# A change to a kernel

A Trainium2 kernel in raw Bass. Each change is traced through the code before it is run; then its result is given, and at the end why.

## The inputs

From the reference program:

~~~python
kernel_name = 'mk_seq_postln_d1_jaxref_r8_d0f9a2'
_drawn_inputs = setup_inputs
def setup_inputs(seed: int=0):
    np.random.seed(seed)
    _w = jnp.asarray
    def _L0_attn_setup():
        import jax, jax.numpy as jnp
        import numpy as np
        B, K, D = (8, 256, 128)
        INNER = 2 * D
        EPS = 1e-05
        def _silu(x):
            return x * jax.nn.sigmoid(x)
        key = jax.random.key(seed)
        k0, k1, k2, k3 = jax.random.split(key, 4)
        s_in = 1.0 / np.sqrt(D)
        s_inner = 1.0 / np.sqrt(INNER)
        return {'x': jax.random.normal(k0, (B, K, D), dtype=jnp.float32), 'w_norm': jnp.ones((D,), dtype=jnp.float32), 'W_in': (jax.random.normal(k1, (2 * INNER, D)) * s_in).astype(jnp.float32), 'W_dt': (jax.random.normal(k2, (INNER, INNER)) * s_inner).astype(jnp.float32), 'b_dt': jnp.zeros((INNER,), dtype=jnp.float32), 'W_out': (jax.random.normal(k3, (D, INNER)) * s_inner).astype(jnp.float32)}
    _L0_attn_in = _L0_attn_setup()
    def _L0_ffn_setup():
        import jax, jax.numpy as jnp
        import numpy as np
        def _binarize(w):
            alpha = jax.lax.stop_gradient(jnp.mean(jnp.abs(w), axis=1, keepdims=True))
            bw = alpha * jnp.sign(w)
            return w + jax.lax.stop_gradient(bw - w)
        key = jax.random.key(seed)
        k1, k2, k3, k4, k5 = jax.random.split(key, 5)
        D, H = (128, 512)
        x = jax.random.normal(k1, (64, 196, D), dtype=jnp.float32)
        w1 = jax.random.normal(k2, (H, D), dtype=jnp.float32) * 0.02
        b1 = jax.random.normal(k3, (H,), dtype=jnp.float32) * 0.02
        w2 = jax.random.normal(k4, (D, H), dtype=jnp.float32) * 0.02
        b2 = jax.random.normal(k5, (D,), dtype=jnp.float32) * 0.02
        return {'x': x, 'w1': w1, 'b1': b1, 'w2': w2, 'b2': b2}
    _L0_ffn_in = _L0_ffn_setup()
    _d = {'L0_attn_x': _L0_attn_in['x'], 'L0_attn_w_norm': _L0_attn_in['w_norm'], 'L0_attn_W_in': _L0_attn_in['W_in'], 'L0_attn_W_dt': _L0_attn_in['W_dt'], 'L0_attn_b_dt': _L0_attn_in['b_dt'], 'L0_attn_W_out': _L0_attn_in['W_out'], 'L0_ffn_w1': _L0_ffn_in['w1'], 'L0_ffn_b1': _L0_ffn_in['b1'], 'L0_ffn_w2': _L0_ffn_in['w2'], 'L0_ffn_b2': _L0_ffn_in['b2']}
    _x0 = _d['L0_attn_x']
    _d['L0_attn_x'] = jax.random.normal(jax.random.fold_in(jax.random.key(seed), 1), (8, 256, 128), dtype=_x0.dtype)
    del _x0
    return _d
def setup_inputs(seed=0):
    import zlib
    import numpy as np
    out = dict(_drawn_inputs(seed))
    spreads = {'L0_attn_w_norm': (1.0, 0.2), 'L0_attn_b_dt': (0.0, 0.8)}
    factors = {'L0_ffn_b1': 8.0, 'L0_ffn_b2': 2.785}
    for name, (base, spread) in spreads.items():
        noise = np.random.default_rng([zlib.crc32(name.encode()), seed]).standard_normal(out[name].shape)
        drawn = base * np.exp(spread * noise) if base else spread * noise
        out[name] = jnp.asarray(drawn.astype(out[name].dtype))
    for name, factor in factors.items():
        out[name] = (out[name] * factor).astype(out[name].dtype)
    return out
~~~

## The kernel

This version passes the check below.

~~~python
from contextlib import ExitStack
import concourse.bass as bass
from concourse import mybir
ALU = mybir.AluOpType
ACT = mybir.ActivationFunctionType
AX_X = mybir.AxisListType.X
F32 = mybir.dt.float32
F32R = mybir.dt.float32r
P = 128
RMS_EPS = 1e-5
LN_EPS = 1e-5
def gated_scan_then_binary_ffn(nc, x, w_norm, W_inT, W_dtT, b_dt, W_outT, w1T, b1, w2T, b2, out):
    TOK, D = x.shape
    INNER = W_dtT.shape[0]
    H = w1T.shape[1]
    SEQ = 256
    GT = 512
    G = TOK // GT
    J = GT // P
    B = GT // SEQ
    C = INNER // P
    HC = H // P
    assert D == P and GT % SEQ == 0 and TOK % GT == 0
    steps = [("u", 0), ("z", 0), ("u", 1), ("l", 0), ("z", 1), ("u", 2), ("l", 1), ("z", 2), ("u", 3), ("z", 3),
             ("l", 2), ("l", 3), ("h", 0), ("h", 1), ("h", 2), ("h", 3)]
    nth = {}
    for kind, g in steps:
        for c in range(HC if kind == "h" else C):
            nth[kind, g, c] = len(nth)
    BANKS = 5
    WARM = 40
    rows_order = [("s", 0), ("s", 1), ("s", 2), ("s", 3), ("y", 0), ("y", 1), ("y", 2), ("y", 3)]
    def rows_count(kind, g):
        return J * (rows_order.index((kind, g)) + 1)
    with ExitStack() as ctx:
        def sb(name, shape, dt=F32):
            return ctx.enter_context(nc.sbuf_tensor(name, shape, dt))
        def ps(name, shape):
            return ctx.enter_context(nc.psum_tensor(name, shape, F32))
        def sem(name):
            return ctx.enter_context(nc.semaphore(name))
        wnorm_sb = sb("wnorm_sb", [P, 1])
        win_sb = sb("win_sb", [P, 2 * INNER])
        win_hi = sb("win_hi", [P, 2 * INNER], F32R)
        win_lo = sb("win_lo", [P, 2 * INNER], F32R)
        wdt_sb = sb("wdt_sb", [P, C, INNER])
        wout_sb = sb("wout_sb", [P, C, D])
        bdt_sb = sb("bdt_sb", [P, C])
        w1T_sb = sb("w1T_sb", [P, H])
        sign1 = sb("sign1", [P, H], F32R)
        abs1 = sb("abs1", [P, H])
        alpha1 = sb("alpha1", [P, HC])
        b1_sb = sb("b1_sb", [P, HC])
        w2T_sb = sb("w2T_sb", [P, HC, D])
        sign2 = sb("sign2", [P, HC, D])
        abs2 = sb("abs2", [P, HC, D])
        bw2T = sb("bw2T", [P, HC, D])
        b2_sb = sb("b2_sb", [P, D])
        ident = sb("ident", [P, P])
        ones = sb("ones", [P, P])
        minus_half = sb("minus_half", [P, J])
        x_sb = sb("x_sb", [P, G, J, D])
        square = sb("square", [P, 2, D])
        sumsq = sb("sumsq", [P, G, J])
        meansq = sb("meansq", [P, G, J])
        rms_inv = sb("rms_inv", [P, G, J])
        xs = sb("xs", [P, 2, J, D])
        hT_hi = sb("hT_hi", [P, 2, GT], F32R)
        hT_lo = sb("hT_lo", [P, 2, GT], F32R)
        u = sb("u", [P, G, C, GT])
        z = sb("z", [P, G, C, GT])
        lam = sb("lam", [P, 2, C, GT])
        s = sb("s", [P, 2, C, GT])
        gated = sb("gated", [P, 2, C, J, P])
        v1 = sb("v1", [P, 2, J, D])
        stats = sb("stats", [P, 2, J, 6])
        mv1 = sb("mv1", [P, G, J, 2])
        vare1 = sb("vare1", [P, G, J])
        rstd1 = sb("rstd1", [P, G, J])
        x1 = sb("x1", [P, G, J, D])
        x1b = sb("x1b", [P, 2, J, D])
        x1T_hi = sb("x1T_hi", [P, 2, GT], F32R)
        x1T_lo = sb("x1T_lo", [P, 2, GT], F32R)
        hid = sb("hid", [P, 2, HC, GT])
        v2 = sb("v2", [P, 2, J, D])
        mv2 = sb("mv2", [P, G, J, 2])
        vare2 = sb("vare2", [P, G, J])
        rstd2 = sb("rstd2", [P, G, J])
        y = sb("y", [P, G, J, D])
        turn = ps("turn", [P, GT])
        rows = [ps(f"rows{i}", [P, J, D]) for i in range(2)]
        wide = [ps(f"wide{i}", [P, GT]) for i in range(BANKS)]
        x_in = [sem(f"x_in{g}") for g in range(G)]
        wnorm_in, win_in, wdt_in, wout_in, bdt_in = (
            sem(n) for n in ("wnorm_in", "win_in", "wdt_in", "wout_in", "bdt_in"))
        w1T_in, b1_in, w2T_in, b2_in = (sem(n) for n in ("w1T_in", "b1_in", "w2T_in", "b2_in"))
        zeroed = sem("zeroed")
        ident_ready = sem("ident_ready")
        power_ready = sem("power_ready")
        ones_ready = sem("ones_ready")
        winhi_ready = sem("winhi_ready")
        winlo_ready = sem("winlo_ready")
        sumsq_ready = sem("sumsq_ready")
        rms_ready = sem("rms_ready")
        xs_ready = sem("xs_ready")
        xT_ready = sem("xT_ready")
        hThi_ready = sem("hThi_ready")
        hTlo_ready = sem("hTlo_ready")
        chunk_ready = sem("chunk_ready")
        chunk_taken = sem("chunk_taken")
        drive_ready = sem("drive_ready")
        scan_done = sem("scan_done")
        gated_ready = sem("gated_ready")
        rows_ready = sem("rows_ready")
        rows_taken = sem("rows_taken")
        stats_done = sem("stats_done")
        var1_ready = sem("var1_ready")
        vare_ready = sem("vare_ready")
        rstd1_ready = sem("rstd1_ready")
        x1_ready = sem("x1_ready")
        x1b_ready = sem("x1b_ready")
        x1T_ready = sem("x1T_ready")
        x1hi_ready = sem("x1hi_ready")
        x1lo_ready = sem("x1lo_ready")
        sign1_ready = sem("sign1_ready")
        sign2_ready = sem("sign2_ready")
        abs_ready = sem("abs_ready")
        sums_ready = sem("sums_ready")
        alpha1_ready = sem("alpha1_ready")
        bw2_ready = sem("bw2_ready")
        var2_ready = sem("var2_ready")
        rstd2_ready = sem("rstd2_ready")
        y_ready = sem("y_ready")
        stored = sem("stored")
        block = ctx.enter_context(nc.Block())
        x_dram = x.rearrange("(g p j) d -> g p j d", p=P, j=J)
        out_dram = out.rearrange("(g p j) d -> g p j d", p=P, j=J)
        @block.sync
        def _(sp):
            sp.dma_start(x_sb[:, 0], x_dram[0]).then_inc(x_in[0], 16)
            sp.dma_start(win_sb[:], W_inT).then_inc(win_in, 16)
            sp.dma_start(wnorm_sb[:], w_norm).then_inc(wnorm_in, 16)
            for g in range(1, G):
                sp.dma_start(x_sb[:, g], x_dram[g]).then_inc(x_in[g], 16)
            sp.dma_start(wdt_sb[:], W_dtT.rearrange("(c p) n -> p c n", p=P)).then_inc(wdt_in, 16)
            sp.dma_start(bdt_sb[:], b_dt).then_inc(bdt_in, 16)
            sp.dma_start(w1T_sb[:], w1T).then_inc(w1T_in, 16)
            sp.dma_start(w2T_sb[:], w2T.rearrange("(c p) d -> p c d", p=P)).then_inc(w2T_in, 16)
            sp.dma_start(wout_sb[:], W_outT.rearrange("(c p) n -> p c n", p=P)).then_inc(wout_in, 16)
            sp.dma_start(b1_sb[:], b1).then_inc(b1_in, 16)
            sp.dma_start(b2_sb[:], b2.to_broadcast([P, D])).then_inc(b2_in, 16)
            for g in range(G):
                sp.wait_ge(y_ready, g + 1)
                sp.dma_start(out_dram[g], y[:, g]).then_inc(stored, 16)
            sp.wait_ge(stored, 16 * G)
        @block.gpsimd
        def _(pool):
            nc.gpsimd.memset(ident[:], 0.0).then_inc(zeroed, 1)
            nc.gpsimd.memset(minus_half[:], -0.5).then_inc(power_ready, 1)
            pool.wait_ge(zeroed, 1)
            nc.gpsimd.affine_select(out=ident[:], in_=ident[:], compare_op=ALU.not_equal, fill=1.0, base=0,
                                    pattern=[[-1, P]], channel_multiplier=1).then_inc(ident_ready, 1)
            nc.gpsimd.memset(ones[:], 1.0).then_inc(ones_ready, 1)
            pool.wait_ge(power_ready, 1)
            def inverse_root(dst, mid, src, mul, eps, n, ready):
                nc.gpsimd.tensor_scalar(mid, src, mul, eps, ALU.mult, ALU.add).then_inc(vare_ready, 1)
                pool.wait_ge(vare_ready, n)
                nc.gpsimd.tensor_tensor(dst, mid, minus_half[:], ALU.pow).then_inc(ready, 1)
            for g in range(G):
                pool.wait_ge(sumsq_ready, J * (g + 1))
                inverse_root(rms_inv[:, g], meansq[:, g], sumsq[:, g], 1.0 / D, RMS_EPS, g + 1, rms_ready)
            for g in range(G):
                pool.wait_ge(var1_ready, J * (g + 1))
                inverse_root(rstd1[:, g], vare1[:, g], mv1[:, g, :, 1], 1.0, LN_EPS, G + g + 1, rstd1_ready)
            for g in range(G):
                pool.wait_ge(var2_ready, J * (g + 1))
                inverse_root(rstd2[:, g], vare2[:, g], mv2[:, g, :, 1], 1.0, LN_EPS, 2 * G + g + 1, rstd2_ready)
        @block.scalar
        def _(act):
            def norm_weight(g):
                act.wait_ge(xT_ready, g + 1)
                if g >= 2:
                    act.wait_ge(chunk_ready, nth["z", g - 2, C - 1] + 1)
                nc.scalar.activation(hT_hi[:, g % 2, :].rearrange("d (p j) -> d j p", j=J),
                                     turn[:].rearrange("d (j p) -> d j p", j=J),
                                     ACT.Copy, scale=wnorm_sb[:, 0:1]).then_inc(hThi_ready, 1)
            def take(key, dst, func, **more):
                i = nth[key]
                act.wait_ge(chunk_ready, i + 1)
                nc.scalar.activation(dst, wide[i % BANKS][:], func, **more).then_inc(chunk_taken, 1)
            def silus(kind, g):
                dst = {"u": u, "z": z}[kind]
                for c in range(C):
                    take((kind, g, c), dst[:, g, c], ACT.Silu)
            def gates(g):
                if g >= 2:
                    act.wait_ge(scan_done, B * C * (g - 1))
                for c in range(C):
                    take(("l", g, c), lam[:, g % 2, c], ACT.Sigmoid, bias=bdt_sb[:, c:c + 1])
            def x1_hi(g):
                act.wait_ge(x1T_ready, g + 1)
                if g >= 2:
                    act.wait_ge(chunk_ready, nth["h", g - 2, HC - 1] + 1)
                nc.scalar.activation(x1T_hi[:, g % 2], turn[:], ACT.Copy).then_inc(x1hi_ready, 1)
            def gelus(g):
                if g >= 2:
                    act.wait_ge(rows_ready, rows_count("y", g - 2))
                for c in range(HC):
                    take(("h", g, c), hid[:, g % 2, c], ACT.Gelu, scale=alpha1[:, c:c + 1], bias=b1_sb[:, c:c + 1])
            nc.scalar.preload_act_table(ACT.Silu)
            act.wait_ge(win_in, 16)
            nc.scalar.activation(win_hi[:], win_sb[:], ACT.Copy).then_inc(winhi_ready, 1)
            act.wait_ge(wnorm_in, 16)
            norm_weight(0)
            silus("u", 0)
            norm_weight(1)
            silus("z", 0)
            silus("u", 1)
            norm_weight(2)
            act.wait_ge(bdt_in, 16)
            gates(0)
            silus("z", 1)
            silus("u", 2)
            norm_weight(3)
            act.wait_ge(w1T_in, 16)
            nc.scalar.activation(sign1[:], w1T_sb[:], ACT.Sign).then_inc(sign1_ready, 1)
            nc.scalar.activation(abs1[:], w1T_sb[:], ACT.Abs).then_inc(abs_ready, 1)
            act.wait_ge(w2T_in, 16)
            nc.scalar.activation(sign2[:], w2T_sb[:], ACT.Sign).then_inc(sign2_ready, 1)
            nc.scalar.activation(abs2[:], w2T_sb[:], ACT.Abs).then_inc(abs_ready, 1)
            gates(1)
            silus("z", 2)
            silus("u", 3)
            silus("z", 3)
            gates(2)
            x1_hi(0)
            gates(3)
            x1_hi(1)
            act.wait_ge(b1_in, 16)
            act.wait_ge(alpha1_ready, 1)
            gelus(0)
            gelus(1)
            x1_hi(2)
            gelus(2)
            x1_hi(3)
            gelus(3)
        @block.tensor
        def _(pe):
            def turn_x(g):
                pe.wait_ge(xs_ready, g + 1)
                if g >= 1:
                    pe.wait_ge(hThi_ready, g)
                    pe.wait_ge(hTlo_ready, g)
                for j in range(J):
                    last = nc.tensor.transpose(turn[:, j * P:(j + 1) * P], xs[:, g % 2, j], ident[:])
                last.then_inc(xT_ready, 1)
            def bank(key):
                i = nth[key]
                if i >= BANKS:
                    pe.wait_ge(chunk_taken, i - BANKS + 1)
                return wide[i % BANKS][:]
            def project_in(kind, g):
                pe.wait_ge(hThi_ready, g + 1)
                for c in range(C):
                    e = "uz".index(kind) * INNER + c * P
                    dst = bank((kind, g, c))
                    nc.tensor.matmul(dst, win_lo[:, e:e + P], hT_hi[:, g % 2], start=True, stop=False)
                    nc.tensor.matmul(dst, win_hi[:, e:e + P], hT_hi[:, g % 2], start=False, stop=False)
                    pe.wait_ge(hTlo_ready, g + 1)
                    nc.tensor.matmul(dst, win_hi[:, e:e + P], hT_lo[:, g % 2],
                                     start=False, stop=True).then_inc(chunk_ready, 1)
            def project_gate(g):
                pe.wait_ge(chunk_taken, nth["u", g, C - 1] + 1)
                for c in range(C):
                    dst = bank(("l", g, c))
                    for k in range(C):
                        last = nc.tensor.matmul(dst, wdt_sb[:, k, c * P:(c + 1) * P], u[:, g, k],
                                                start=(k == 0), stop=(k == C - 1))
                    last.then_inc(chunk_ready, 1)
            def project_out(g):
                n = rows_order.index(("s", g))
                pe.wait_ge(gated_ready, g + 1)
                pe.wait_ge(rows_taken, n - 1) if n >= 2 else None
                for j in range(J):
                    for k in range(C):
                        last = nc.tensor.matmul(rows[n % 2][:, j], gated[:, g % 2, k, j], wout_sb[:, k],
                                                start=(k == 0), stop=(k == C - 1))
                    last.then_inc(rows_ready, 1)
            def turn_x1(g):
                pe.wait_ge(x1_ready, J * (g + 1))
                if g >= 1:
                    pe.wait_ge(x1hi_ready, g)
                    pe.wait_ge(x1lo_ready, g)
                for j in range(J):
                    last = nc.tensor.transpose(turn[:, j * P:(j + 1) * P], x1[:, g, j], ident[:])
                last.then_inc(x1T_ready, 1)
            def ffn_in(g):
                pe.wait_ge(x1hi_ready, g + 1)
                for c in range(HC):
                    dst = bank(("h", g, c))
                    w = sign1[:, c * P:(c + 1) * P]
                    nc.tensor.matmul(dst, w, x1T_hi[:, g % 2], start=True, stop=False)
                    pe.wait_ge(x1lo_ready, g + 1)
                    nc.tensor.matmul(dst, w, x1T_lo[:, g % 2], start=False, stop=True).then_inc(chunk_ready, 1)
            def ffn_out(g):
                n = rows_order.index(("y", g))
                pe.wait_ge(rows_taken, n - 1)
                pe.wait_ge(chunk_taken, nth["h", g, HC - 1] + 1)
                for j in range(J):
                    for c in range(HC):
                        last = nc.tensor.matmul(rows[n % 2][:, j], hid[:, g % 2, c, j * P:(j + 1) * P], bw2T[:, c],
                                                start=(c == 0), stop=(c == HC - 1))
                    last.then_inc(rows_ready, 1)
            def weight_sizes():
                pe.wait_ge(ones_ready, 1)
                pe.wait_ge(abs_ready, 2)
                pe.wait_ge(hTlo_ready, G)
                pe.wait_ge(hThi_ready, G)
                for c in range(HC):
                    nc.tensor.matmul(turn[:, c:c + 1], abs1[:, c * P:(c + 1) * P], ones[:, 0:1], start=True, stop=True)
                for c in range(HC):
                    last = nc.tensor.matmul(turn[:, P:2 * P], ones[:], abs2[:, c], start=(c == 0), stop=(c == HC - 1))
                last.then_inc(sums_ready, 1)
            pe.wait_ge(ident_ready, 1)
            for i in range(WARM):
                nc.tensor.transpose(wide[0][:, 0:P], ident[:], ident[:])
            turn_x(0)
            pe.wait_ge(winhi_ready, 1)
            pe.wait_ge(winlo_ready, 1)
            project_in("u", 0)
            turn_x(1)
            project_in("z", 0)
            project_in("u", 1)
            turn_x(2)
            pe.wait_ge(wdt_in, 16)
            project_gate(0)
            project_in("z", 1)
            project_in("u", 2)
            turn_x(3)
            project_gate(1)
            pe.wait_ge(wout_in, 16)
            project_out(0)
            project_in("z", 2)
            project_in("u", 3)
            project_in("z", 3)
            project_out(1)
            weight_sizes()
            project_gate(2)
            pe.wait_ge(alpha1_ready, 1)
            pe.wait_ge(bw2_ready, 1)
            turn_x1(0)
            project_gate(3)
            turn_x1(1)
            pe.wait_ge(sign1_ready, 1)
            ffn_in(0)
            project_out(2)
            ffn_in(1)
            project_out(3)
            ffn_out(0)
            turn_x1(2)
            ffn_in(2)
            ffn_out(1)
            turn_x1(3)
            ffn_in(3)
            ffn_out(2)
            ffn_out(3)
        @block.vector
        def _(dve):
            def sums_of_squares(g):
                dve.wait_ge(x_in[g], 16)
                for j in range(J):
                    if g or j >= 2:
                        dve.wait_ge(sumsq_ready, J * g + j - 1)
                    nc.vector.tensor_tensor_reduce(square[:, j % 2], x_sb[:, g, j], x_sb[:, g, j], 1.0, 0.0,
                                                   ALU.mult, ALU.add, sumsq[:, g, j:j + 1]).then_inc(sumsq_ready, 1)
            def win_low():
                dve.wait_ge(win_in, 16)
                dve.wait_ge(winhi_ready, 1)
                nc.vector.tensor_tensor(win_lo[:], win_sb[:], win_hi[:].bitcast(F32),
                                        ALU.subtract).then_inc(winlo_ready, 1)
            def scale_rows(g):
                dve.wait_ge(rms_ready, g + 1)
                if g >= 2:
                    dve.wait_ge(xT_ready, g - 1)
                nc.vector.tensor_tensor(xs[:, g % 2], x_sb[:, g], rms_inv[:, g, :, None].to_broadcast([P, J, D]),
                                        ALU.mult).then_inc(xs_ready, 1)
            def norm_weight_low(g):
                dve.wait_ge(hThi_ready, g + 1)
                if g >= 2:
                    dve.wait_ge(chunk_ready, nth["z", g - 2, C - 1] + 1)
                at = "d (p j) -> d j p"
                nc.vector.scalar_tensor_tensor(out=hT_lo[:, g % 2, :].rearrange(at, j=J),
                                               in0=turn[:].rearrange("d (j p) -> d j p", j=J),
                                               scalar=wnorm_sb[:, 0:1],
                                               in1=hT_hi[:, g % 2, :].bitcast(F32).rearrange(at, j=J),
                                               op0=ALU.mult, op1=ALU.subtract).then_inc(hTlo_ready, 1)
            def drive(g):
                dve.wait_ge(chunk_taken, nth["l", g, C - 1] + 1)
                if g >= 2:
                    dve.wait_ge(gated_ready, g - 1)
                nc.vector.scalar_tensor_tensor(out=s[:, g % 2], in0=lam[:, g % 2], scalar=1.0, in1=u[:, g],
                                               op0=ALU.subtract, op1=ALU.mult).then_inc(drive_ready, 1)
            def scan(g):
                dve.wait_ge(drive_ready, g + 1)
                for c in range(C):
                    for b in range(B):
                        at = slice(b * SEQ, (b + 1) * SEQ)
                        nc.vector.tensor_tensor_scan(s[:, g % 2, c, at], lam[:, g % 2, c, at], s[:, g % 2, c, at],
                                                     0.0, ALU.mult, ALU.subtract).then_inc(scan_done, 1)
            def gate_out(g):
                dve.wait_ge(scan_done, B * C * (g + 1))
                dve.wait_ge(chunk_taken, nth["z", g, C - 1] + 1)
                if g >= 2:
                    dve.wait_ge(rows_ready, rows_count("s", g - 2))
                at = "d c (p j) -> d c p j"
                nc.vector.tensor_tensor(gated[:, g % 2].rearrange("d c j p -> d c p j"), s[:, g % 2].rearrange(at, j=J),
                                        z[:, g].rearrange(at, j=J), ALU.mult).then_inc(gated_ready, 1)
            def statistics(v, mv, n, ready):
                dve.wait_ge(rows_taken, n + 1)
                for j in range(J):
                    nc.vector.bn_stats(stats[:, n % 2, j], v[:, j]).then_inc(stats_done, 1)
                for j in range(J):
                    dve.wait_ge(stats_done, J * n + j + 1)
                    nc.vector.bn_aggr(mv[:, j], stats[:, n % 2, j]).then_inc(ready, 1)
            def residual1(g):
                n = rows_order.index(("s", g))
                dve.wait_ge(rows_ready, rows_count("s", g))
                nc.vector.scalar_tensor_tensor(out=v1[:, g % 2], in0=x_sb[:, g], scalar=2.0, in1=rows[n % 2][:],
                                               op0=ALU.mult, op1=ALU.add).then_inc(rows_taken, 1)
                statistics(v1[:, g % 2], mv1[:, g], n, var1_ready)
            def layernorm1(g):
                dve.wait_ge(rstd1_ready, g + 1)
                for j in range(J):
                    nc.vector.tensor_scalar(x1[:, g, j], v1[:, g % 2, j], mv1[:, g, j, 0:1], rstd1[:, g, j:j + 1],
                                            ALU.subtract, ALU.mult).then_inc(x1_ready, 1)
            def x1_lo(g):
                dve.wait_ge(x1hi_ready, g + 1)
                if g >= 2:
                    dve.wait_ge(chunk_ready, nth["h", g - 2, HC - 1] + 1)
                nc.vector.tensor_tensor(x1T_lo[:, g % 2], turn[:], x1T_hi[:, g % 2].bitcast(F32),
                                        ALU.subtract).then_inc(x1lo_ready, 1)
            def add_b2(g):
                dve.wait_ge(x1_ready, J * (g + 1))
                if g >= 2:
                    dve.wait_ge(rows_taken, rows_order.index(("y", g - 2)) + 1)
                nc.vector.tensor_tensor(x1b[:, g % 2], x1[:, g], b2_sb[:, None, :].to_broadcast([P, J, D]),
                                        ALU.add).then_inc(x1b_ready, 1)
            def residual2(g):
                n = rows_order.index(("y", g))
                dve.wait_ge(x1b_ready, g + 1)
                dve.wait_ge(rows_ready, rows_count("y", g))
                nc.vector.tensor_tensor(v2[:, g % 2], x1b[:, g % 2], rows[n % 2][:], ALU.add).then_inc(rows_taken, 1)
                statistics(v2[:, g % 2], mv2[:, g], n, var2_ready)
            def layernorm2(g):
                dve.wait_ge(rstd2_ready, g + 1)
                for j in range(J):
                    last = nc.vector.tensor_scalar(y[:, g, j], v2[:, g % 2, j], mv2[:, g, j, 0:1], rstd2[:, g, j:j + 1],
                                                   ALU.subtract, ALU.mult)
                last.then_inc(y_ready, 1)
            def weight_scales():
                dve.wait_ge(sums_ready, 1)
                dve.wait_ge(sign2_ready, 1)
                nc.vector.tensor_scalar(alpha1[:], turn[:, 0:HC], 1.0 / D, None, ALU.mult).then_inc(alpha1_ready, 1)
                nc.vector.scalar_tensor_tensor(out=bw2T[:], in0=sign2[:], scalar=1.0 / H,
                                               in1=turn[:, None, P:2 * P].to_broadcast([P, HC, D]),
                                               op0=ALU.mult, op1=ALU.mult).then_inc(bw2_ready, 1)
            sums_of_squares(0)
            win_low()
            scale_rows(0)
            sums_of_squares(1)
            dve.wait_ge(wnorm_in, 16)
            norm_weight_low(0)
            scale_rows(1)
            sums_of_squares(2)
            norm_weight_low(1)
            scale_rows(2)
            sums_of_squares(3)
            norm_weight_low(2)
            scale_rows(3)
            drive(0)
            scan(0)
            gate_out(0)
            norm_weight_low(3)
            drive(1)
            scan(1)
            residual1(0)
            gate_out(1)
            layernorm1(0)
            weight_scales()
            residual1(1)
            dve.wait_ge(b2_in, 16)
            add_b2(0)
            layernorm1(1)
            x1_lo(0)
            drive(2)
            scan(2)
            gate_out(2)
            x1_lo(1)
            add_b2(1)
            drive(3)
            scan(3)
            gate_out(3)
            residual1(2)
            layernorm1(2)
            residual1(3)
            layernorm1(3)
            x1_lo(2)
            residual2(0)
            layernorm2(0)
            add_b2(2)
            x1_lo(3)
            residual2(1)
            layernorm2(1)
            add_b2(3)
            residual2(2)
            layernorm2(2)
            residual2(3)
            layernorm2(3)
def kernel(L0_attn_x, L0_attn_w_norm, L0_attn_W_in, L0_attn_W_dt, L0_attn_b_dt, L0_attn_W_out,
           L0_ffn_w1, L0_ffn_b1, L0_ffn_w2, L0_ffn_b2):
    import numpy as _np
    import concourse.bacc as _bacc
    from concourse import mybir as _mybir
    from concourse.bass_utils import run_bass_kernel_spmd as _run
    def columns(v):
        return _np.asarray(v).reshape(-1, P).T
    shape = _np.asarray(L0_attn_x).shape
    laid_out = {
        "x": _np.asarray(L0_attn_x).reshape(-1, shape[-1]),
        "w_norm": columns(L0_attn_w_norm),
        "W_inT": _np.asarray(L0_attn_W_in).T,
        "W_dtT": _np.asarray(L0_attn_W_dt).T,
        "b_dt": columns(L0_attn_b_dt),
        "W_outT": _np.asarray(L0_attn_W_out).T,
        "w1T": _np.asarray(L0_ffn_w1).T,
        "b1": columns(L0_ffn_b1),
        "w2T": _np.asarray(L0_ffn_w2).T,
        "b2": _np.asarray(L0_ffn_b2).reshape(1, -1),
    }
    nc = _bacc.Bacc("TRN2", target_bir_lowering=False, num_devices=1)
    arrays, args = {}, []
    for name, a in laid_out.items():
        a = _np.ascontiguousarray(a)
        arrays[f"in_{name}"] = a
        args.append(nc.dram_tensor(f"in_{name}", a.shape, _mybir.dt.from_np(a.dtype), kind="ExternalInput").ap())
    args.append(nc.dram_tensor("out_y", laid_out["x"].shape, _mybir.dt.float32, kind="ExternalOutput").ap())
    gated_scan_then_binary_ffn(nc, *args)
    r = _run(nc, [arrays], core_ids=[0])
    return r.results[0]["out_y"].reshape(shape)
~~~

## The check

Each version is built for the chip and then run in the instruction-level simulator with its race detector on. The run must end, and the outputs must be finite and agree with the reference within bounds. A version can fail by a data race, a semaphore race, a deadlock, NaN or inf, wrong values, a read of memory that it has not written, or a refusal by the build. The simulator fills memory that was never written with NaN and refuses most reads of bytes that still belong to an earlier tile.

## Change 1, to the kernel above

~~~diff
--- before.py
+++ after.py
@@ -27,11 +27,15 @@
     for kind, g in steps:
         for c in range(HC if kind == "h" else C):
             nth[kind, g, c] = len(nth)
-    BANKS = 5
-    WARM = 40
-    rows_order = [("s", 0), ("s", 1), ("s", 2), ("s", 3), ("y", 0), ("y", 1), ("y", 2), ("y", 3)]
-    def rows_count(kind, g):
-        return J * (rows_order.index((kind, g)) + 1)
+    BANKS = 4
+    HALVES = 2
+    JH = J // HALVES
+    WARM = 24
+    rows_order = [("s", 0, 0), ("s", 1, 0), ("s", 2, 0), ("y", 0, 0), ("y", 0, 1), ("s", 3, 0)]
+    rows_order += [("y", g, half) for g in range(1, G) for half in range(HALVES)]
+    ROW_BANKS = 3
+    def unit(kind, g, half=0):
+        return rows_order.index((kind, g, half))
     with ExitStack() as ctx:
         def sb(name, shape, dt=F32):
             return ctx.enter_context(nc.sbuf_tensor(name, shape, dt))
@@ -88,7 +92,8 @@
         rstd2 = sb("rstd2", [P, G, J])
         y = sb("y", [P, G, J, D])
         turn = ps("turn", [P, GT])
-        rows = [ps(f"rows{i}", [P, J, D]) for i in range(2)]
+        rows = [ps(f"rows{i}", [P, J, D]) for i in range(ROW_BANKS)]
+        sizes = rows[1][:].rearrange("p j d -> p (j d)")
         wide = [ps(f"wide{i}", [P, GT]) for i in range(BANKS)]
         x_in = [sem(f"x_in{g}") for g in range(G)]
         wnorm_in, win_in, wdt_in, wout_in, bdt_in = (
@@ -137,22 +142,27 @@
         out_dram = out.rearrange("(g p j) d -> g p j d", p=P, j=J)
         @block.sync
         def _(sp):
-            sp.dma_start(x_sb[:, 0], x_dram[0]).then_inc(x_in[0], 16)
+            def load_x(g):
+                sp.dma_start(x_sb[:, g], x_dram[g]).then_inc(x_in[g], 16)
+            load_x(0)
             sp.dma_start(win_sb[:], W_inT).then_inc(win_in, 16)
+            sp.dma_start(w2T_sb[:], w2T.rearrange("(c p) d -> p c d", p=P)).then_inc(w2T_in, 16)
             sp.dma_start(wnorm_sb[:], w_norm).then_inc(wnorm_in, 16)
-            for g in range(1, G):
-                sp.dma_start(x_sb[:, g], x_dram[g]).then_inc(x_in[g], 16)
+            load_x(1)
+            sp.dma_start(w1T_sb[:], w1T).then_inc(w1T_in, 16)
+            load_x(2)
             sp.dma_start(wdt_sb[:], W_dtT.rearrange("(c p) n -> p c n", p=P)).then_inc(wdt_in, 16)
+            load_x(3)
             sp.dma_start(bdt_sb[:], b_dt).then_inc(bdt_in, 16)
-            sp.dma_start(w1T_sb[:], w1T).then_inc(w1T_in, 16)
-            sp.dma_start(w2T_sb[:], w2T.rearrange("(c p) d -> p c d", p=P)).then_inc(w2T_in, 16)
             sp.dma_start(wout_sb[:], W_outT.rearrange("(c p) n -> p c n", p=P)).then_inc(wout_in, 16)
             sp.dma_start(b1_sb[:], b1).then_inc(b1_in, 16)
             sp.dma_start(b2_sb[:], b2.to_broadcast([P, D])).then_inc(b2_in, 16)
             for g in range(G):
-                sp.wait_ge(y_ready, g + 1)
-                sp.dma_start(out_dram[g], y[:, g]).then_inc(stored, 16)
-            sp.wait_ge(stored, 16 * G)
+                for half in range(HALVES):
+                    at = slice(half * JH, (half + 1) * JH)
+                    sp.wait_ge(y_ready, J * g + (half + 1) * JH)
+                    sp.dma_start(out_dram[g][:, at], y[:, g, at]).then_inc(stored, 16)
+            sp.wait_ge(stored, 16 * G * HALVES)
         @block.gpsimd
         def _(pool):
             nc.gpsimd.memset(ident[:], 0.0).then_inc(zeroed, 1)
@@ -165,7 +175,7 @@
             def inverse_root(dst, mid, src, mul, eps, n, ready):
                 nc.gpsimd.tensor_scalar(mid, src, mul, eps, ALU.mult, ALU.add).then_inc(vare_ready, 1)
                 pool.wait_ge(vare_ready, n)
-                nc.gpsimd.tensor_tensor(dst, mid, minus_half[:], ALU.pow).then_inc(ready, 1)
+                nc.gpsimd.tensor_tensor(dst, mid, minus_half[:, 0:dst.shape[1]], ALU.pow).then_inc(ready, 1)
             for g in range(G):
                 pool.wait_ge(sumsq_ready, J * (g + 1))
                 inverse_root(rms_inv[:, g], meansq[:, g], sumsq[:, g], 1.0 / D, RMS_EPS, g + 1, rms_ready)
@@ -173,8 +183,11 @@
                 pool.wait_ge(var1_ready, J * (g + 1))
                 inverse_root(rstd1[:, g], vare1[:, g], mv1[:, g, :, 1], 1.0, LN_EPS, G + g + 1, rstd1_ready)
             for g in range(G):
-                pool.wait_ge(var2_ready, J * (g + 1))
-                inverse_root(rstd2[:, g], vare2[:, g], mv2[:, g, :, 1], 1.0, LN_EPS, 2 * G + g + 1, rstd2_ready)
+                for half in range(HALVES):
+                    at = slice(half * JH, (half + 1) * JH)
+                    pool.wait_ge(var2_ready, J * g + (half + 1) * JH)
+                    inverse_root(rstd2[:, g, at], vare2[:, g, at], mv2[:, g, at, 1], 1.0, LN_EPS,
+                                 2 * G + HALVES * g + half + 1, rstd2_ready)
         @block.scalar
         def _(act):
             def norm_weight(g):
@@ -204,12 +217,16 @@
                 nc.scalar.activation(x1T_hi[:, g % 2], turn[:], ACT.Copy).then_inc(x1hi_ready, 1)
             def gelus(g):
                 if g >= 2:
-                    act.wait_ge(rows_ready, rows_count("y", g - 2))
+                    act.wait_ge(rows_ready, unit("y", g - 2, HALVES - 1) + 1)
                 for c in range(HC):
                     take(("h", g, c), hid[:, g % 2, c], ACT.Gelu, scale=alpha1[:, c:c + 1], bias=b1_sb[:, c:c + 1])
             nc.scalar.preload_act_table(ACT.Silu)
             act.wait_ge(win_in, 16)
             nc.scalar.activation(win_hi[:], win_sb[:], ACT.Copy).then_inc(winhi_ready, 1)
+            act.wait_ge(w2T_in, 16)
+            nc.scalar.activation(abs2[:], w2T_sb[:], ACT.Abs).then_inc(abs_ready, 1)
+            act.wait_ge(w1T_in, 16)
+            nc.scalar.activation(abs1[:], w1T_sb[:], ACT.Abs).then_inc(abs_ready, 1)
             act.wait_ge(wnorm_in, 16)
             norm_weight(0)
             silus("u", 0)
@@ -217,17 +234,13 @@
             silus("z", 0)
             silus("u", 1)
             norm_weight(2)
+            nc.scalar.activation(sign2[:], w2T_sb[:], ACT.Sign).then_inc(sign2_ready, 1)
             act.wait_ge(bdt_in, 16)
             gates(0)
             silus("z", 1)
             silus("u", 2)
             norm_weight(3)
-            act.wait_ge(w1T_in, 16)
             nc.scalar.activation(sign1[:], w1T_sb[:], ACT.Sign).then_inc(sign1_ready, 1)
-            nc.scalar.activation(abs1[:], w1T_sb[:], ACT.Abs).then_inc(abs_ready, 1)
-            act.wait_ge(w2T_in, 16)
-            nc.scalar.activation(sign2[:], w2T_sb[:], ACT.Sign).then_inc(sign2_ready, 1)
-            nc.scalar.activation(abs2[:], w2T_sb[:], ACT.Abs).then_inc(abs_ready, 1)
             gates(1)
             silus("z", 2)
             silus("u", 3)
@@ -277,15 +290,18 @@
                         last = nc.tensor.matmul(dst, wdt_sb[:, k, c * P:(c + 1) * P], u[:, g, k],
                                                 start=(k == 0), stop=(k == C - 1))
                     last.then_inc(chunk_ready, 1)
+            def free_rows(n):
+                if n >= ROW_BANKS:
+                    pe.wait_ge(rows_taken, n - ROW_BANKS + 1)
             def project_out(g):
-                n = rows_order.index(("s", g))
+                n = unit("s", g)
                 pe.wait_ge(gated_ready, g + 1)
-                pe.wait_ge(rows_taken, n - 1) if n >= 2 else None
+                free_rows(n)
                 for j in range(J):
                     for k in range(C):
-                        last = nc.tensor.matmul(rows[n % 2][:, j], gated[:, g % 2, k, j], wout_sb[:, k],
+                        last = nc.tensor.matmul(rows[n % ROW_BANKS][:, j], gated[:, g % 2, k, j], wout_sb[:, k],
                                                 start=(k == 0), stop=(k == C - 1))
-                    last.then_inc(rows_ready, 1)
+                last.then_inc(rows_ready, 1)
             def turn_x1(g):
                 pe.wait_ge(x1_ready, J * (g + 1))
                 if g >= 1:
@@ -303,28 +319,29 @@
                     pe.wait_ge(x1lo_ready, g + 1)
                     nc.tensor.matmul(dst, w, x1T_lo[:, g % 2], start=False, stop=True).then_inc(chunk_ready, 1)
             def ffn_out(g):
-                n = rows_order.index(("y", g))
-                pe.wait_ge(rows_taken, n - 1)
                 pe.wait_ge(chunk_taken, nth["h", g, HC - 1] + 1)
-                for j in range(J):
-                    for c in range(HC):
-                        last = nc.tensor.matmul(rows[n % 2][:, j], hid[:, g % 2, c, j * P:(j + 1) * P], bw2T[:, c],
-                                                start=(c == 0), stop=(c == HC - 1))
+                for half in range(HALVES):
+                    n = unit("y", g, half)
+                    free_rows(n)
+                    for i in range(JH):
+                        j = half * JH + i
+                        for c in range(HC):
+                            last = nc.tensor.matmul(rows[n % ROW_BANKS][:, i], hid[:, g % 2, c, j * P:(j + 1) * P],
+                                                    bw2T[:, c], start=(c == 0), stop=(c == HC - 1))
                     last.then_inc(rows_ready, 1)
             def weight_sizes():
                 pe.wait_ge(ones_ready, 1)
                 pe.wait_ge(abs_ready, 2)
-                pe.wait_ge(hTlo_ready, G)
-                pe.wait_ge(hThi_ready, G)
                 for c in range(HC):
-                    nc.tensor.matmul(turn[:, c:c + 1], abs1[:, c * P:(c + 1) * P], ones[:, 0:1], start=True, stop=True)
+                    nc.tensor.matmul(sizes[:, c:c + 1], abs1[:, c * P:(c + 1) * P], ones[:, 0:1], start=True, stop=True)
                 for c in range(HC):
-                    last = nc.tensor.matmul(turn[:, P:2 * P], ones[:], abs2[:, c], start=(c == 0), stop=(c == HC - 1))
+                    last = nc.tensor.matmul(sizes[:, P:2 * P], ones[:], abs2[:, c], start=(c == 0), stop=(c == HC - 1))
                 last.then_inc(sums_ready, 1)
             pe.wait_ge(ident_ready, 1)
             for i in range(WARM):
                 nc.tensor.transpose(wide[0][:, 0:P], ident[:], ident[:])
             turn_x(0)
+            weight_sizes()
             pe.wait_ge(winhi_ready, 1)
             pe.wait_ge(winlo_ready, 1)
             project_in("u", 0)
@@ -343,20 +360,19 @@
             project_in("z", 2)
             project_in("u", 3)
             project_in("z", 3)
-            project_out(1)
-            weight_sizes()
             project_gate(2)
             pe.wait_ge(alpha1_ready, 1)
             pe.wait_ge(bw2_ready, 1)
             turn_x1(0)
+            project_out(1)
             project_gate(3)
-            turn_x1(1)
             pe.wait_ge(sign1_ready, 1)
             ffn_in(0)
             project_out(2)
+            turn_x1(1)
+            ffn_out(0)
+            project_out(3)
             ffn_in(1)
-            project_out(3)
-            ffn_out(0)
             turn_x1(2)
             ffn_in(2)
             ffn_out(1)
@@ -411,23 +427,23 @@
                 dve.wait_ge(scan_done, B * C * (g + 1))
                 dve.wait_ge(chunk_taken, nth["z", g, C - 1] + 1)
                 if g >= 2:
-                    dve.wait_ge(rows_ready, rows_count("s", g - 2))
+                    dve.wait_ge(rows_ready, unit("s", g - 2) + 1)
                 at = "d c (p j) -> d c p j"
                 nc.vector.tensor_tensor(gated[:, g % 2].rearrange("d c j p -> d c p j"), s[:, g % 2].rearrange(at, j=J),
                                         z[:, g].rearrange(at, j=J), ALU.mult).then_inc(gated_ready, 1)
-            def statistics(v, mv, n, ready):
-                dve.wait_ge(rows_taken, n + 1)
-                for j in range(J):
+            def statistics(v, mv, n, tiles, ready):
+                for j in tiles:
                     nc.vector.bn_stats(stats[:, n % 2, j], v[:, j]).then_inc(stats_done, 1)
-                for j in range(J):
+                for j in tiles:
                     dve.wait_ge(stats_done, J * n + j + 1)
                     nc.vector.bn_aggr(mv[:, j], stats[:, n % 2, j]).then_inc(ready, 1)
             def residual1(g):
-                n = rows_order.index(("s", g))
-                dve.wait_ge(rows_ready, rows_count("s", g))
-                nc.vector.scalar_tensor_tensor(out=v1[:, g % 2], in0=x_sb[:, g], scalar=2.0, in1=rows[n % 2][:],
+                n = unit("s", g)
+                dve.wait_ge(rows_ready, n + 1)
+                nc.vector.scalar_tensor_tensor(out=v1[:, g % 2], in0=x_sb[:, g], scalar=2.0, in1=rows[n % ROW_BANKS][:],
                                                op0=ALU.mult, op1=ALU.add).then_inc(rows_taken, 1)
-                statistics(v1[:, g % 2], mv1[:, g], n, var1_ready)
+                dve.wait_ge(rows_taken, n + 1)
+                statistics(v1[:, g % 2], mv1[:, g], g, range(J), var1_ready)
             def layernorm1(g):
                 dve.wait_ge(rstd1_ready, g + 1)
                 for j in range(J):
@@ -442,27 +458,30 @@
             def add_b2(g):
                 dve.wait_ge(x1_ready, J * (g + 1))
                 if g >= 2:
-                    dve.wait_ge(rows_taken, rows_order.index(("y", g - 2)) + 1)
+                    dve.wait_ge(rows_taken, unit("y", g - 2, HALVES - 1) + 1)
                 nc.vector.tensor_tensor(x1b[:, g % 2], x1[:, g], b2_sb[:, None, :].to_broadcast([P, J, D]),
                                         ALU.add).then_inc(x1b_ready, 1)
             def residual2(g):
-                n = rows_order.index(("y", g))
                 dve.wait_ge(x1b_ready, g + 1)
-                dve.wait_ge(rows_ready, rows_count("y", g))
-                nc.vector.tensor_tensor(v2[:, g % 2], x1b[:, g % 2], rows[n % 2][:], ALU.add).then_inc(rows_taken, 1)
-                statistics(v2[:, g % 2], mv2[:, g], n, var2_ready)
+                for half in range(HALVES):
+                    n = unit("y", g, half)
+                    at = slice(half * JH, (half + 1) * JH)
+                    dve.wait_ge(rows_ready, n + 1)
+                    nc.vector.tensor_tensor(v2[:, g % 2, at], x1b[:, g % 2, at], rows[n % ROW_BANKS][:, 0:JH],
+                                            ALU.add).then_inc(rows_taken, 1)
+                    dve.wait_ge(rows_taken, n + 1)
+                    statistics(v2[:, g % 2], mv2[:, g], G + g, range(half * JH, (half + 1) * JH), var2_ready)
             def layernorm2(g):
-                dve.wait_ge(rstd2_ready, g + 1)
                 for j in range(J):
-                    last = nc.vector.tensor_scalar(y[:, g, j], v2[:, g % 2, j], mv2[:, g, j, 0:1], rstd2[:, g, j:j + 1],
-                                                   ALU.subtract, ALU.mult)
-                last.then_inc(y_ready, 1)
+                    dve.wait_ge(rstd2_ready, HALVES * g + j // JH + 1)
+                    nc.vector.tensor_scalar(y[:, g, j], v2[:, g % 2, j], mv2[:, g, j, 0:1], rstd2[:, g, j:j + 1],
+                                            ALU.subtract, ALU.mult).then_inc(y_ready, 1)
             def weight_scales():
                 dve.wait_ge(sums_ready, 1)
                 dve.wait_ge(sign2_ready, 1)
-                nc.vector.tensor_scalar(alpha1[:], turn[:, 0:HC], 1.0 / D, None, ALU.mult).then_inc(alpha1_ready, 1)
+                nc.vector.tensor_scalar(alpha1[:], sizes[:, 0:HC], 1.0 / D, None, ALU.mult).then_inc(alpha1_ready, 1)
                 nc.vector.scalar_tensor_tensor(out=bw2T[:], in0=sign2[:], scalar=1.0 / H,
-                                               in1=turn[:, None, P:2 * P].to_broadcast([P, HC, D]),
+                                               in1=sizes[:, None, P:2 * P].to_broadcast([P, HC, D]),
                                                op0=ALU.mult, op1=ALU.mult).then_inc(bw2_ready, 1)
             sums_of_squares(0)
             win_low()
@@ -481,35 +500,35 @@
             scan(0)
             gate_out(0)
             norm_weight_low(3)
+            weight_scales()
             drive(1)
             scan(1)
             residual1(0)
             gate_out(1)
             layernorm1(0)
-            weight_scales()
+            drive(2)
+            x1_lo(0)
+            scan(2)
+            gate_out(2)
             residual1(1)
+            drive(3)
+            layernorm1(1)
+            scan(3)
+            gate_out(3)
+            x1_lo(1)
             dve.wait_ge(b2_in, 16)
             add_b2(0)
-            layernorm1(1)
-            x1_lo(0)
-            drive(2)
-            scan(2)
-            gate_out(2)
-            x1_lo(1)
+            residual1(2)
+            residual2(0)
+            layernorm1(2)
             add_b2(1)
-            drive(3)
-            scan(3)
-            gate_out(3)
-            residual1(2)
-            layernorm1(2)
             residual1(3)
+            x1_lo(2)
+            layernorm2(0)
             layernorm1(3)
-            x1_lo(2)
-            residual2(0)
-            layernorm2(0)
+            residual2(1)
+            x1_lo(3)
             add_b2(2)
-            x1_lo(3)
-            residual2(1)
             layernorm2(1)
             add_b2(3)
             residual2(2)
~~~

### Trace

1. The diff, hunk by hunk.
 - Constants: BANKS 5 to 4, HALVES=2, JH=2, WARM 24, `rows_order` with halves, ROW_BANKS=3.
 - PSUM: three `rows` banks; `sizes` is a view of `rows[1]`.
 - sync: loads reordered; stores per half on `y_ready`.
 - gpsimd: `minus_half` sliced; rstd2 per half.
 - scalar: `abs2`, `abs1` moved ahead of `norm_weight(0)`; `sign2` after `norm_weight(2)`; `sign1` stays after `norm_weight(3)`; `gelus` threshold.
 - tensor: `free_rows`, one `rows_ready` per unit, `ffn_out` by halves, `weight_sizes` into `rows[1]` after `turn_x(0)`, waits on hThi/hTlo removed, tail reordered.
 - vector: `statistics` gets a `tiles` list and a new n; `residual2` by halves; `layernorm2` per-tile; tail reordered.

2. Sizes: TOK=2048, GT=512, so G=4, J=4, B=2, C=2, HC=4. PSUM holds turn 1 + rows 3 + wide 4 = 8 banks of 2 KiB, which the Trainium skill's PSUM page gives as the whole of a partition. It fits exactly.

3. Does the reordered tail match `rows_order`? Units: s0=0, s1=1, s2=2, y0a=3, y0b=4, s3=5, y1a=6, y1b=7. PE issues `project_out` 0, 1, 2, then `ffn_out(0)`, `project_out(3)`, and later `ffn_out(1)`. DVE runs `residual1` 0, 1, 2, `residual2(0)`, `residual1(3)`, `residual2(1)`. Both agree with the numbering, so `rows_ready` and `rows_taken` count the units they name. `free_rows(3)` waits for 1, `free_rows(5)` for 3.

4. Is `rows[1]` overwritten while `weight_scales` reads it? The first other writer is `project_out(1)`, n=1, with no `free_rows` wait. Ahead of it PE executes `pe.wait_ge(alpha1_ready, 1)` and `pe.wait_ge(bw2_ready, 1)`, which the two reading instructions increment. `project_out(0)` uses `rows[0]`, another bank. Closed. `abs_ready` reaches 2 from ACT before any PE dependence other than DMA waits, so the early `weight_sizes` is not stuck.

5. The removed waits on `hTlo_ready`, G and `hThi_ready`, G also protected `turn` before `turn_x1(0)`. `project_in("u", 3)` still waits `hThi_ready` 4 and `hTlo_ready` 4, and it precedes `turn_x1(0)` on PE. Closed by those lines.

6. Wide banks with BANKS=4: twelve two-chunk steps give indices 0 to 23, and h0 holds 24 to 27. Index 24 waits `chunk_taken` 21 and index 27 waits 24, which `gates(3)` supplies. `ffn_in(0)` therefore finishes before `gelus(0)`, and PE reaches `turn_x1(1)`, which ACT's `x1_hi(1)` needs ahead of `gelus(0)`. No cycle. h1 at 28 waits for 25, from `gelus(0)`.

7. Do DVE's middle steps depend on later PE work? `drive(2)` needs `chunk_taken` 22, from `project_gate(2)`, before `turn_x1(0)`. `x1_lo(0)` needs `x1_hi(0)`, fed by `turn_x1(0)` and `layernorm1(0)`, both earlier. `residual1(1)` needs `project_out(1)`, after `turn_x1(0)`. `drive(3)` needs 24, from `project_gate(3)`. `x1_lo(1)` needs `turn_x1(1)`, after `project_out(2)`, which needs `gated_ready` 3 from `gate_out(2)`, earlier on DVE. These proceed.

8. WAR on v1: `residual1(2)` overwrites slot 0, read by `layernorm1(0)`. Its wait `rows_ready` 3 follows `turn_x1(0)` on PE, which waited `x1_ready` 4. Ordered.

9. Now the semaphore in `statistics`. The lines are `nc.vector.bn_stats(...).then_inc(stats_done, 1)` for each tile and `dve.wait_ge(stats_done, J * n + j + 1)`. `residual1` passes n = g; `residual2` passes `G + g`. The thresholds assume that all four `residual1` calls (16 increments) precede any `residual2`. Does the new DVE order do that?
 - `residual1(0)`, n=0: increments to 4, waits 1 to 4.
 - `residual1(1)`, n=1: to 8, waits 5 to 8.
 - `residual1(2)`, n=2: to 12, waits 9 to 12.
 - Next with statistics is `residual2(0)`, not `residual1(3)`. Half 0: n = 4, tiles 0 and 1. Two `bn_stats` bring `stats_done` to 14. The first wait asks for 4·4 + 0 + 1 = 17.

10. Can anything else raise `stats_done` from 14 to 17? Its only increment is in `statistics`, which only the vector block calls. The missing ones come from half 1 of `residual2(0)` and from `residual1(3)`, both after the wait in the same in-order stream. Hence DVE stays there on every schedule.

11. Is that wait reached? `residual2(0)` needs `x1b_ready` 1, from `add_b2(0)`, and `rows_ready` 4, from `ffn_out(0)` half 0: `chunk_taken` 28 from `gelus(0)` and `rows_taken` 1. `gelus(0)` follows `x1_hi(1)`, whose `turn_x1(1)` is met. `rows_taken` 4 comes from the add itself. So DVE arrives and stops.

12. Remaining places, briefly. `minus_half[:, 0:dst.shape[1]]` gives 4 columns for full groups and 2 for halves, matching `dst`. `y_ready` waits 4g+2 and 4g+4 match per-tile increments. rstd2 thresholds 2g + j//2 + 1 match two increments per group. Loads each keep their own semaphore, and `w2T_in`, `w1T_in` are waited before `abs2`, `abs1`. No earlier fault appears.

13. Weighing: the wide, turn and rows reuse is ordered, and no operand is newly illegal. The `stats_done` threshold of 17 against an attainable 14 is certain and needs no timing. Pool then waits for `var2_ready` 2 and sync for `y_ready` 2, neither ever arriving. The forecast is a hang on the vector queue in `residual2(0)`.

Verdict before the run: it deadlocks (chance of passing: 2 in 100).

### Result

The version deadlocked.

~~~text
DeadlockException: Deadlock detected!
simulate(): machine quiescent with 29 timeline(s) still parked — deadlock:
  core 0 I-121: parked on SemWait { wait: SyncWait { sync_type: semaphore, id: 133, ant_name: Some("var1_ready"), wait_mode: sem_ge_imm, wait_value: Some(16), wait_reg: None }, receive_overhead_ns: 35 }
  core 0 I-252: parked on SemWait { wait: SyncWait { sync_type: semaphore, id: 138, ant_name: Some("x1T_ready"), wait_mode: sem_ge_imm, wait_value: Some(3), wait_reg: None }, receive_overhead_ns: 4 }
  core 0 I-561: parked on SemWait { wait: SyncWait { sync_type: semaphore, id: 136, ant_name: Some("x1_ready"), wait_mode: sem_ge_imm, wait_value: Some(12), wait_reg: None }, receive_overhead_ns: 12 }
[cut]
~~~

## Trying a fix

Step 9 found it. In the printed part of the cut message, `var1_ready` 16 lacks `residual1(3)`, and `x1_ready` 12 lacks `layernorm1(2)`, holding up `x1T_ready` 3. Step 13 named `var2_ready` 2 too early. Thresholds need the vector order, which `rows_order` already holds.

~~~diff
--- before.py
+++ after.py
@@ -37,4 +37,6 @@
     def unit(kind, g, half=0):
         return rows_order.index((kind, g, half))
+    def group(kind, g):
+        return [key[:2] for key in rows_order if key[2] == 0].index((kind, g))
     with ExitStack() as ctx:
         def sb(name, shape, dt=F32):
@@ -444,5 +446,5 @@
                                                op0=ALU.mult, op1=ALU.add).then_inc(rows_taken, 1)
                 dve.wait_ge(rows_taken, n + 1)
-                statistics(v1[:, g % 2], mv1[:, g], g, range(J), var1_ready)
+                statistics(v1[:, g % 2], mv1[:, g], group("s", g), range(J), var1_ready)
             def layernorm1(g):
                 dve.wait_ge(rstd1_ready, g + 1)
@@ -471,5 +473,5 @@
                                             ALU.add).then_inc(rows_taken, 1)
                     dve.wait_ge(rows_taken, n + 1)
-                    statistics(v2[:, g % 2], mv2[:, g], G + g, range(half * JH, (half + 1) * JH), var2_ready)
+                    statistics(v2[:, g % 2], mv2[:, g], group("y", g), range(half * JH, (half + 1) * JH), var2_ready)
             def layernorm2(g):
                 for j in range(J):
~~~

`residual2(0)` becomes group 3 and waits for 13 to 16; `residual1(3)` becomes group 4 and waits for 17 to 20. Every threshold is then met by increments already issued. The `stats` slots alternate in execution order, with a later wait between a slot's reads and its next writes. Pool gets `var1_ready` 16 before `layernorm2(0)` needs `rstd2_ready`. The remaining risk is a race in the tail that the deadlock hid; the recounted bank and slot waits speak against it. Chance of passing: 90 in 100.

The patched version passed the check.

The run confirms that the new thresholds are reachable and that the reordered tail ends without a race; the patched version was not run on a chip. It cures the fault: `group` numbers the `residual1` and `residual2` calls in the order in which the vector block makes them, and the two halves of one `residual2` share a number. No wait is added, and the new order and the halves of `residual2` stay.

## Why change 1 failed

A threshold on a counting semaphore must be reachable from increments that do not themselves stand behind the wait. The rule comes from the code: one in-order stream both raises `stats_done` and waits on it. Before the change `n` came from `rows_order`, which listed the calls in the order of the vector block. A chip would hang too, since nothing else raises the semaphore; not run.

The trace in hindsight. The trace's forecast was right, and steps 9 and 10 decided it.

Step 13 is false in "Pool then waits for `var2_ready` 2": Pool has to finish its rstd1 loop first and is parked there on `var1_ready` 16, as the message shows. The vector queue's own line is not printed; the printed waits place its stop after `residual1(2)` and before the end of `layernorm1(2)`, and the count in steps 9 and 10 names the wait.

The message also settles that `turn_x1(1)`, `x1_hi(1)`, `gelus(0)` and `gelus(1)` got through, since the scalar queue is parked at `x1_hi(2)` and the tensor queue at `turn_x1(2)`; steps 6 and 7 hold that far. The pass of the patched version bears out the rest of the reordered tail, which the deadlock had kept from running.

To carry over. When calls that share one counting semaphore are reordered on an in-order queue, recount each wait's threshold against the increments that do not stand behind it in the new order, especially where the threshold is computed from a group number.
